# A change to a kernel

A Trainium2 kernel in raw Bass. Each change is traced through the code before it is run; then its result is given, and at the end why.

## The inputs

From the reference program:

~~~python
kernel_name = 'mk_decoder_postln_d1_seqx_r4_0a7646'
~~~

The reference program's inputs, by name, type and shape:

~~~text
x: float32 [2, 512, 256]
ctx_768: float32 [2, 1024, 192]
mask_BxS_bk0: bool [2, 512]
L0_attn_Wq: float32 [256, 256]
L0_attn_bq: float32 [256]
L0_attn_Wk: float32 [256, 256]
L0_attn_bk: float32 [256]
L0_attn_Wv: float32 [256, 256]
L0_attn_bv: float32 [256]
L0_attn_Wo: float32 [256, 256]
L0_attn_bo: float32 [256]
L0_xattn_Wq: float32 [256, 256]
L0_xattn_Wkv: float32 [512, 192]
L0_ffn_W_r: float32 [256, 256]
L0_ffn_W_k: float32 [256, 256]
L0_ffn_W_v: float32 [256, 256]
L0_ffn_mu_r: float32 [256]
L0_ffn_mu_k: float32 [256]
~~~

## The kernel

This version passes the check below. Parts that the changes do not touch are left out, as marked.

~~~python
from contextlib import ExitStack
import concourse.bass as bass
from concourse import mybir
F32 = mybir.dt.float32
BF16 = mybir.dt.bfloat16
I32 = mybir.dt.int32
U8 = mybir.dt.uint8
ALU = mybir.AluOpType
ACT = mybir.ActivationFunctionType
AX = mybir.AxisListType.X
P = 128
B, S, D = 2, 512, 256
H, HD = 16, 16
S2, DC = 1024, 192
CC = D // P
XC = 96
QT = S // P
KB = S // P
XKB = S2 // P
HG = 4
UNITS = H // HG
PAIRS = H // 2
VW = HD + 1
EPS = 1e-5
QSCALE = float(HD) ** -0.5
Q_PARTS = (0, 0, 0, 1, 1, 2)
K_PARTS = (2, 0, 1, 0, 1, 0)
SPLIT_ROWS = HD * len(Q_PARTS)
MAX_ROW = SPLIT_ROWS
MAX_ROWS = 2 * HG
CROSS_ROWS = SPLIT_ROWS + MAX_ROWS
SELF_ROWS = CROSS_ROWS + 3
PRING = 6
SELF_A = B * PAIRS
CROSS_A = B * UNITS
# ... lines 36 to 41 stand in the diff
    last_step = max(when.values()) + 3
    def proj(w, b, halves=1):
# ... lines 44 to 74 stand in the diff
        if m is not None:
            order.append(("chain", m))
        for i in range(8):
# ... lines 78 to 93 left out
            if c is not None:
# ... lines 95 to 99 left out
                if i == 5:
                    order.append(("norm", u))
        if s == PAIRS + 2:
            order.append(("kxread", 0))
# ... lines 104 to 111 stand in the diff
    order = plan()
    items = [e for e in order if e[0] in ("proj", "val", "xval", "mean", "norm", "attnT", "wo", "x1T", "x2T", "fk",
                                          "fr", "fv")]
    nth = {e: n for n, e in enumerate(items)}
    ON_ACT = ("xval", "mean", "attnT", "x1T", "x2T", "fk", "fr")
    rank = {}
    for e in items:
# ... lines 119 to 124 stand in the diff
    split_rank = {e: sum(1 for f in splits[:split_no[e] + 1] if fast(f) == fast(e)) for e in splits}
    ctx = ExitStack()
    with ctx:
# ... lines 128 to 131 left out
        def sem(name):
            return ctx.enter_context(nc.semaphore(name))
        ops = [sb(f"ops{b}", [P, 2, H, S], BF16) for b in range(B)]
# ... lines 135 to 142 left out
        x_sb = sb("x_sb", [P, B, QT, D])
        xT_sb = sb("xT_sb", [P, B, CC, S])
        ctx_sb = sb("ctx_sb", [P, 2, S2])
        attn = sb("attn", [P, B, QT, D])
        w_qk = sb("w_qk", [P, CC, 2 * D])
        w_v, w_o, w_xq = (sb(f"w{n}", [P, CC, D]) for n in ("v", "o", "xq"))
# ... lines 149 to 154 stand in the diff
        identf = sb("identf", [P, P])
        identb = sb("identb", [P, P], BF16)
        cols_sb = sb("cols_sb", [P, 4, CC])
        bq_c, bk_c, mur_c, muk_c = (cols_sb[:, n, :] for n in range(4))
# ... lines 159 to 167 left out
        mv = sb("mv", [P, QT, 2])
        ve = sb("ve", [P, QT])
        rstd = sb("rstd", [P, QT])
        nhalf = sb("nhalf", [P, QT])
# ... lines 172 to 177 left out
        count_i = sb("count_i", [1, B], I32)
# ... lines 179 to 182 left out
        xrd = sb("xrd", [P, HG])
        cmax = sb("cmax", [P, HG])
        tile_att, tile_rare, tile_sel = w_v, bv_r[:, :], bo_r[:, :]
# ... lines 186 to 199 stand in the diff
        psT = ps("psT", [P, 2, S], BF16)
        psN = ps("psN", [P, 2, S])
# ... lines 202 to 204 left out
        in_qk, in_ident, in_v, in_ctx, in_late, in_mask, in_ffn = (
            sem(n) for n in ("in_qk", "in_ident", "in_v", "in_ctx", "in_late", "in_mask", "in_ffn"))
        in_const = [sem(f"in_const{b}") for b in range(B)]
        init_done = sem("init_done")
        INIT = 7
        bank_full = sem("bank_full")
        dve_emptied, act_emptied = sem("dve_emptied"), sem("act_emptied")
        dve_split, pool_split = sem("dve_split"), sem("pool_split")
        scr_written = [sem(f"scr_written{n}") for n in range(2)]
# ... lines 214 to 219 stand in the diff
        b_full, exp_done = sem("b_full"), sem("exp_done")
        c_done, outT_ready = sem("c_done"), sem("outT_ready")
        var_ready, rstd_ready, ln_done = sem("var_ready"), sem("rstd_ready"), sem("ln_done")
        residual, filled = sem("residual"), sem("filled")
        dve_step, pool_step = sem("dve_step"), sem("pool_step")
        count_ready = sem("count_ready")
        passed = sem("passed")
        gate = [sem(f"gate{b}") for b in range(B)]
        rare_over = [sem(f"rare_over{b}") for b in range(B)]
        X = [{n: sem(f"x{n}{b}") for n in ("a_full", "a_max", "max2", "parts", "turned", "rows", "b_full", "exp", "c_done",
# ... lines 230 to 237 stand in the diff
            eng.wait_ge(act_emptied if e[0] in ON_ACT else dve_emptied, rank[e])
        def wait_split(eng, e):
            eng.wait_ge(dve_split if fast(e) else pool_split, split_rank[e])
        def wait_written(eng, k):
            eng.wait_ge(scr_written[k % 2], 16 * 3 * (k // 2 + 1))
# ... lines 243 to 245 left out
        for s in range(UNITS + 2):
            for i in range(8):
# ... lines 248 to 251 left out
                if i == 3:
                    if s >= 2:
                        job += [("O", s - 2), ("norm", s - 2)]
                    if 1 <= s <= UNITS:
                        job.append(("M", s - 1))
                if i >= 4 and 1 <= s <= UNITS:
# ... lines 258 to 276 stand in the diff
        @block.sync
        def _(sp):
            def load(dst, src, s):
                sp.dma_start(dst, src).then_inc(s, 16)
            def wide(w):
                return w.rearrange("(c p) n -> p c n", p=P)
            def stacked(w, b, dc):
                return scr[w][b, dc].rearrange("g d h t -> (g d) h t")
# ... lines 285 to 287 left out
            load(w_v[:, :, :], wide(wv), in_v)
            load(bv_r[:, :], bv.rearrange("(a n) -> a n", a=1).broadcast_to([P, D]), in_v)
            load(xT_sb[:, 1, :, :], xT[1].rearrange("(c p) t -> p c t", p=P), in_v)
# ... lines 291 to 297 stand in the diff
                    wait_split(sp, e)
                    places = scr[w][b, dc].rearrange("g d h t -> (d h) g t")
                    for j in range(3):
# ... lines 301 to 303 left out
                        sp.dma_start(dst, parts[:, k % 2, j, :].unsqueeze(1).broadcast_to([P, dst.shape[1], S]))\
                          .then_inc(scr_written[k % 2], 16)
                    if w == "k":
# ... lines 307 to 313 stand in the diff
                elif e[0] == "kxread":
                    b = e[1]
                    last = split_no[("proj", "x", b, CC - 1, 1)]
                    wait_written(sp, last)
                    wait_written(sp, last - 1)
                    sp.wait_ge(b_full, 8 * PAIRS * (b + 1))
# ... lines 320 to 322 left out
                elif e[0] == "qxread":
                    b = e[1]
                    last = split_no[("proj", "c", b, CC - 1, 0)]
                    wait_written(sp, last)
                    wait_written(sp, last - 1)
                    for dc in range(CC):
                        load(qx[b][0:SPLIT_ROWS, 8 * dc:8 * dc + 8, :], stacked("c", b, dc)[:, :, LAST * P:S], qx_in[b])
                    if b == B - 1:
                        sp.wait_ge(c_done, SELF_U)
                        for dst, src in ((w_k2, wkT), (w_r, wrT), (w_v2, wvT)):
                            load(dst, wide(src), in_ffn)
                elif e[0] == "rare":
# ... lines 335 to 346 stand in the diff
            def step(ins):
                steps[0] += 1
                ins.then_inc(pool_step, 1)
                pool.wait_ge(pool_step, steps[0])
            pool.memset(mparts[:, :, :, :, :], 0.0).then_inc(init_done, 1)
            pool.memset(vs[:, :, :, :, HD:VW], 1.0).then_inc(init_done, 1)
            pool.memset(v_cross[:, :, :, :, HD:VW], 1.0).then_inc(init_done, 1)
# ... lines 354 to 360 stand in the diff
                        ins = pool.tensor_tensor(x_sb[:, b, q, :], x_sb[:, b, q, :], bo_r[:, :], ALU.add)
                    ins.then_inc(residual, 1)
                elif e[0] == "proj" and not fast(e):
                    k = split_no[e]
                    pool.wait_ge(dve_emptied, rank[e])
# ... lines 366 to 369 left out
                    step(pool.tensor_tensor(v, v, pt[:, 0, :], ALU.subtract))
                    step(pool.tensor_copy(pt[:, 1, :], v))
# ... lines 372 to 379 stand in the diff
                        for f in job:
                            if f[0] == "M":
                                g = f[1]
                                pool.wait_ge(X[b]["max2"], at("max2", g + 1))
                                if g >= 1:
                                    pool.wait_ge(X[b]["turned"], at("turned", g))
                                pool.tensor_tensor(xparts[:, :, 0], xmax[:, :], minus[:, :], ALU.mult)\
                                    .then_inc(X[b]["parts"], 1)
                                pool.wait_ge(X[b]["parts"], at("parts", 3 * g + 1))
# ... lines 389 to 394 left out
        def _(act):
# ... lines 396 to 403 left out
            act.dma_start(x_sb[:, 0, :, :], x[0].rearrange("(q p) d -> p q d", p=P)).then_inc(in_late, 16)
            act.dma_start(x_sb[:, 1, :, :], x[1].rearrange("(q p) d -> p q d", p=P)).then_inc(in_late, 16)
            act.dma_start(bo_r[:, :], bo.rearrange("(a n) -> a n", a=1).broadcast_to([P, D])).then_inc(in_late, 16)
            act.dma_start(w_o[:, :, :], wo.rearrange("(c p) n -> p c n", p=P)).then_inc(in_late, 16)
            act.dma_start(w_xq[:, :, :], xwqT.rearrange("(c p) n -> p c n", p=P)).then_inc(in_late, 16)
            act.wait_ge(in_ident, 16)
# ... lines 410 to 415 stand in the diff
                    if a < SELF_A:
                        head = 2 * a + i // 4
                        if i % 4 == 0 and head >= PRING:
                            act.wait_ge(c_done, (head - PRING) // HG + 1)
# ... lines 420 to 441 left out
                elif kind == "O":
# ... lines 443 to 447 left out
                    act.activation(outT[:, 0:w], psC[:, 0:w], ACT.Copy).then_inc(outT_ready, 1)
                elif kind in ON_ACT:
                    act.wait_ge(bank_full, nth[e] + 1)
                    bk_ = bank(e)
                    if kind == "xval":
                        _, b, i = e
                        for j in range(2):
                            ins = act.activation(v_cross[:, b, 2 * i + j, :, 0:HD],
# ... lines 456 to 468 stand in the diff
                    act.wait_ge(bank_full, nth[("attnT", b, CC - 1)] + 1)
                    wait_emptied(act, ("mean", b))
# ... lines 471 to 484 stand in the diff
                        for f in job:
                            if f[0] == "B":
                                _, g, i = f
                                act.wait_ge(X[b]["b_full"], at("b_full", 8 * g + i + 1))
                                if g >= 1 and i == 0:
                                    act.wait_ge(X[b]["c_done"], at("c_done", g))
                                act.activation(pcross[:, RARE, i // 2, 4 * (i % 2):4 * (i % 2) + 4, :]
                                               .rearrange("p k t -> p (k t)"), psB[:, i % 2, :], ACT.Exp)\
                                   .then_inc(X[b]["exp"], 1)
# ... lines 494 to 500 stand in the diff
                                g = f[1]
                                act.wait_ge(X[b]["c_done"], at("c_done", g + 1))
                                if g >= 1:
                                    act.wait_ge(X[b]["n_full"], at("n_full", g))
                                act.activation(outT[:, 0:P], psC[:, 0:P], ACT.Copy).then_inc(X[b]["outT"], 1)
        @block.vector
        def _(dve):
            steps = [0]
            def step(ins):
                steps[0] += 1
                ins.then_inc(dve_step, 1)
                dve.wait_ge(dve_step, steps[0])
            dve.memset(psC[:, :], 0.0).then_inc(init_done, 1)
            for at_e, e in enumerate(order):
                kind = e[0]
                if e == ("A", 0, 0):
# ... lines 517 to 521 left out
                    step(dve.tensor_reduce(behind[0:1, :], live[0:1, :, :], AX, ALU.max))
                    dve.tensor_scalar(count_i[0:1, :], behind[0:1, :], 0.0, None, ALU.add).then_inc(count_ready, 1)
# ... lines 524 to 529 stand in the diff
                    if i == 0 and a >= 2:
                        dve.wait_ge(max_parts, a - 1)
                    dve.wait_ge(a_full, n + 1)
                    dve.tensor_reduce(mx[:, a % 2, i:i + 1], psA[:, n % 2, :], AX, ALU.max).then_inc(a_max, 1)
# ... lines 534 to 552 left out
                elif kind == "ctxsum":
# ... lines 554 to 556 left out
                    if b:
                        dve.wait_ge(bank_full, nth[("mean", 0)] + 1)
# ... lines 559 to 567 stand in the diff
                    if kind == "proj":
                        _, w, b, dc, half = e
# ... lines 570 to 588 left out
                    elif kind == "val":
                        _, b, half = e
                        dve.wait_ge(in_v, 16 * 3)
                        for j in range(2):
                            ins = dve.tensor_tensor(vs[:, b, 2 * half + j, :, 0:HD],
# ... lines 594 to 596 left out
                    elif kind == "norm":
# ... lines 598 to 604 left out
                        for q in range(tiles):
                            dst = attn[:, b, q, :] if u < SELF_U else tile_att[:, b, :]
                            ins = dve.tensor_tensor(
                                dst[:, 64 * g:64 * g + 64].rearrange("p (j d) -> p j d", j=HG),
                                turned[:, q, :, 0:HD], rden[:, q, :].unsqueeze(2).broadcast_to([P, HG, HD]), ALU.mult)
                        ins.then_inc(dve_emptied, 1)
                    elif kind == "wo":
                        _, b, half = e
                        dve.wait_ge(residual, b + 1)
# ... lines 614 to 649 stand in the diff
                elif kind == "select":
                    b = e[1]
                    dve.wait_ge(filled, b + 1)
                    wait_emptied(dve, ("norm", SELF_U + UNITS * b + UNITS - 1))
# ... lines 654 to 666 stand in the diff
                    def settle():
                        done = order[:at_e]
                        def count(k):
# ... lines 670 to 676 left out
                    for t, at in rare_tiles(dve, b, settle):
                        for f in job:
                            if f[0] == "A":
                                _, g, i = f
# ... lines 681 to 701 left out
                        dve.wait_ge(X[b]["n_done"], at("n_done", 2 * UNITS))
                        dve.memset(gate_pad[:, :], 0.0)
                        dve.tensor_copy(mcur[:, :], mask_q[:, b, bass.ts(t, 1)]).then_inc(X[b]["n_done"], 1)
                        dve.tensor_copy(tile_sel, meanv[:, b, :]).then_inc(X[b]["n_done"], 1)
                        dve.wait_ge(X[b]["n_done"], at("n_done", 2 * UNITS + 2))
                        dve.memset(gate_pad[:, :], 0.0)
                        dve.copy_predicated(tile_sel, mcur[:, :].broadcast_to([P, D]), tile_rare)\
                           .then_inc(X[b]["n_done"], 1)
# ... lines 710 to 718 stand in the diff
                bk_ = bank(e)
                for c0, c1, pairs in terms:
# ... lines 721 to 737 stand in the diff
                    _, w, b, dc, half = e
                    if w == "x":
# ... lines 740 to 743 left out
                    if w == "c":
                        pe.wait_ge(in_late, 16 * 5)
                        wait_emptied(pe, ("x1T", b, CC - 1))
                        wt = w_xq[:, :, :]
                    else:
# ... lines 749 to 751 left out
                        wt = w_qk[:, :, 0:D] if w == "q" else w_qk[:, :, D:2 * D]
# ... lines 753 to 759 stand in the diff
                    project(e, [(j * D, j * D + D, [(ctx_sb[0:XC, c, (2 * i + j) * P:(2 * i + j + 1) * P],
                                                     w_kv[:, c, D:2 * D]) for c in range(2)]) for j in range(2)])
# ... lines 762 to 768 left out
                elif kind == "attnT":
                    _, b, dc = e
                    wait_emptied(pe, ("norm", UNITS * b + UNITS - 1))
                    turn(e, [attn[:, b, q, dc * P:dc * P + P] for q in range(QT)])
# ... lines 773 to 794 stand in the diff
                    if n >= 2:
# ... lines 796 to 802 left out
                    else:
                        b, g = cross(a)
                        h, half = HG * g + i // 2, i % 2
# ... lines 806 to 820 left out
                elif kind == "B":
                    _, a, i = e
# ... lines 823 to 839 left out
                elif kind == "C":
                    _, u, kb = e
# ... lines 842 to 857 left out
                    if kb == blocks - 1:
# ... lines 859 to 874 stand in the diff
                                g = f[1]
                                pe.wait_ge(X[b]["parts"], at("parts", 3 * (g + 1)))
                                if g:
                                    pe.wait_ge(X[b]["rows"], at("rows", g))
                                pe.transpose(psT[0:MAX_ROWS, 0, 0:P], xparts[:, :, :].rearrange("p j c -> p (j c)"),
                                             identb[:, :]).then_inc(X[b]["turned"], 1)
                            elif f[0] == "B":
                                _, g, i = f
                                if i == 0:
                                    pe.wait_ge(X[b]["rows"], at("rows", g + 1))
                                if 8 * g + i >= 2:
                                    pe.wait_ge(X[b]["exp"], at("exp", 8 * g + i - 1))
                                h = HG * g + i // 2
                                for k in range(4):
# ... lines 889 to 895 stand in the diff
                                if kb == 0:
                                    pe.wait_ge(X[b]["exp"], at("exp", 8 * (g + 1)))
                                    if g:
                                        pe.wait_ge(X[b]["outT"], at("outT", g))
# ... lines 900 to 911 left out
def kernel(**inputs):
# ... lines 913 to 926 left out
    hi = term.astype(ml_dtypes.bfloat16)
# ... lines 928 to 952 left out
~~~

## The check

Each version is built for the chip and then run in the instruction-level simulator with its race detector on. The run must end, and the outputs must be finite and agree with the reference within bounds. A version can fail by a data race, a semaphore race, a deadlock, NaN or inf, wrong values, a read of memory that it has not written, or a refusal by the build. The simulator fills memory that was never written with NaN and refuses most reads of bytes that still belong to an earlier tile.

## Change 1, to the kernel above

~~~diff
--- before.py
+++ after.py
@@ -36,6 +36,11 @@
 SELF_U = B * UNITS
 LAST = QT - 1
 M_AT = 2
+PARTS = ((0, LAST), (LAST, QT), (0, QT))
+ALL = 2
+def by_bank(part):
+    lo, hi = PARTS[part]
+    return [(q, min(q + 2, hi)) for q in range(lo, hi, 2)]
 def plan():
     at_step = list(range(SELF_A + UNITS)) + [None, None] + list(range(SELF_A + UNITS, SELF_A + CROSS_A))
     when = {a: s for s, a in enumerate(at_step) if a is not None}
@@ -44,31 +49,50 @@
         return [("proj", w, b, dc, half) for dc in range(CC) for half in range(halves)]
     def two(kind, b):
         return [(kind, b, n) for n in range(2)]
+    def x2T(b, part):
+        return [("x2T", b, part, cc) for cc in range(CC)]
+    def fk(b, part):
+        return [("fk", b, part, dc) for dc in range(CC)]
+    def fr(b, part):
+        return [("fr", b, part, n) for n in range(len(by_bank(part)))]
+    def fv(b, part):
+        return [("fv",) + e[1:] for e in fr(b, part)]
     xval = [[("xval", b, n) for n in range(XKB // 2)] for b in range(B)]
     q, k, px = ([proj(w, b, n) for b in range(B)] for w, n in (("q", 1), ("k", 1), ("x", 2)))
     order = [q[0][0], k[0][0], q[0][1]] + two("val", 0) + xval[0] + [k[0][1]]
     first = when[SELF_A - 1] + 3
+    after = first + 1
+    cross1 = when[SELF_A + UNITS]
     placed = {
-        1: {2: [q[1][0]], 6: [k[1][0]]},
-        2: {1: [("bias", 0), ("bias", 1)], 5: [q[1][1]]},
-        3: {2: [k[1][1]], 6: [px[0][0]]},
-        5: {2: [px[0][1]], 6: [px[0][2]]},
-        7: {2: [px[0][3]], 4: [("ctxsum", 0)], 5: [("val", 1, 0)], 7: [("mean", 0)]},
-        8: {3: [("ctxsum", 1)]},
-        9: {2: [("val", 1, 1)], 4: [px[1][0]], 6: [xval[1][0]]},
-        first - 7: {1: two("attnT", 0), 5: two("wo", 0)},
-        first - 6: {1: [("lnA", 1, 0)], 5: [("lnB", 1, 0), px[1][1]]},
-        first - 5: {1: two("x1T", 0), 5: proj("c", 0), 7: [("qxread", 0)]},
-        first - 4: {1: [("fill", 0)], 5: [px[1][2]]},
-        first - 3: {2: [px[1][3]], 4: [xval[1][1]], 6: [xval[1][2]]},
-        first - 1: {2: [xval[1][3]], 6: [("mean", 1)]},
-        first + 1: {0: two("attnT", 1), 3: two("wo", 1), 5: [("lnA", 1, 1)]},
-        first + 2: {0: [("lnB", 1, 1)], 1: two("x1T", 1), 4: proj("c", 1), 5: [("qxread", 1)]},
-        first + 3: {1: [("fill", 1)]},
-        first + 4: {6: [("select", 0), ("rare", 0)], 7: [("lnA", 2, 0)]},
-        first + 5: {2: [("lnB", 2, 0)], 4: two("x2T", 0), 5: [("mixA", 0)], 7: [("mixB", 0)]},
-        first + 6: {1: two("fk", 0), 4: two("fr", 0), 7: [("fv", 0, 0)]},
-        first + 7: {1: [("fv", 0, 1)], 2: [("lnA", 3, 0)], 6: [("lnB", 3, 0)]},
+        1: {3: [q[1][0]]},
+        2: {1: [("bias", 0), ("bias", 1)], 3: [k[1][0]]},
+        3: {3: [px[0][0]]},
+        4: {3: [px[0][1]]},
+        5: {3: [px[0][2]], 6: [("val", 1, 0)]},
+        6: {3: [px[0][3]]},
+        7: {2: [("ctxsum", 0)], 3: [("val", 1, 1)], 5: [("mean", 0), ("ctxload", 1)]},
+        8: {3: [q[1][1]]},
+        9: {3: [k[1][1]]},
+        10: {3: [("ctxsum", 1), px[1][0]]},
+        11: {1: two("attnT", 0), 3: [xval[1][0]], 5: two("wo", 0)},
+        12: {1: [("lnA", 1, 0, ALL)], 3: [px[1][1]], 5: [("lnB", 1, 0, ALL)]},
+        13: {1: two("x1T", 0), 5: proj("c", 0), 7: [("qxread", 0)]},
+        14: {1: [("fill", 0)], 5: [px[1][2]]},
+        15: {3: [px[1][3]], 6: [xval[1][1]]},
+        17: {3: [xval[1][2]], 6: [xval[1][3]]},
+        first: {5: [("mean", 1)]},
+        after: {0: [("rare", 0)], 1: two("attnT", 1), 3: two("wo", 1), 4: [("lnA", 1, 1, ALL)], 6: [("lnB", 1, 1, ALL)]},
+        after + 1: {0: two("x1T", 1), 2: proj("c", 1), 3: [("qxread", 1)], 4: [("lnA", 2, 0, 0)],
+                    6: [("lnB", 2, 0, 0)], 7: x2T(0, 0)},
+        after + 2: {0: [("mixA", 0, 0)], 1: [("fill", 1)], 3: [("mixB", 0, 0)], 4: fk(0, 0), 5: [fr(0, 0)[0]],
+                    6: [fr(0, 0)[1]], 7: [("rare", 1)]},
+        cross1: {0: [("lnA", 2, 1, 0)], 1: [fv(0, 0)[0]], 2: [fv(0, 0)[1], ("lnB", 2, 1, 0)], 4: x2T(1, 0),
+                 5: [("mixA", 1, 0)], 6: [("select", 0), ("lnA", 2, 0, 1)], 7: [("lnB", 2, 0, 1)]},
+        cross1 + 1: {0: [("mixB", 1, 0)], 2: fk(1, 0), 3: x2T(0, 1), 4: [fr(1, 0)[0], ("mixA", 0, 1)], 5: [fr(1, 0)[1]],
+                     7: [("mixB", 0, 1)]},
+        cross1 + 2: {0: fk(0, 1), 2: fr(0, 1), 4: [fv(1, 0)[0]], 5: [fv(1, 0)[1]], 6: fv(0, 1)},
+        cross1 + 3: {0: [("lnA", 3, 0, 0)], 2: [("lnB", 3, 0, 0)], 4: [("lnA", 3, 0, 1)], 6: [("lnB", 3, 0, 1)]},
+        cross1 + 4: {0: [("lnA", 3, 1, 0)], 3: [("lnB", 3, 1, 0)]},
     }
     for s in range(last_step + 1):
         m = next((a for a in when if when[a] == s - 1), None)
@@ -104,8 +128,8 @@
         if s == when[SELF_A - 1] + 2:
             order.append(("kxread", 1))
     b = B - 1
-    order += [("select", b), ("rare", b), ("lnA", 2, b), ("lnB", 2, b)] + two("x2T", b) + [("mixA", b), ("mixB", b)]
-    order += two("fk", b) + two("fr", b) + two("fv", b) + [("lnA", 3, b), ("lnB", 3, b)]
+    order += [("select", b), ("lnA", 2, b, 1), ("lnB", 2, b, 1)] + x2T(b, 1) + [("mixA", b, 1), ("mixB", b, 1)]
+    order += fk(b, 1) + fr(b, 1) + fv(b, 1) + [("lnA", 3, b, 1), ("lnB", 3, b, 1)]
     return order
 def decoder_layer(nc, x, xT, ctxT, mask, wqk, cols, wv, bv, wo, bo, xwqT, xwkvT, wrT, wkT, wvT, k_rows, q_rows, ident,
                   out):
@@ -119,6 +143,8 @@
         rank[e] = sum(1 for f in items[:nth[e] + 1] if (f[0] in ON_ACT) == (e[0] in ON_ACT))
     splits = [e for e in items if e[0] == "proj"]
     split_no = {e: k for k, e in enumerate(splits)}
+    mixB_no = {e: n for n, e in enumerate(e for e in order if e[0] == "mixB")}
+    fk_no = {e: n + 1 for n, e in enumerate(e for e in order if e[0] == "fk")}
     ln_no = {e[1:]: n + 1 for n, e in enumerate(e for e in order if e[0] == "lnA")}
     def fast(e):
         return e[1] == "c" or e in splits[:2]
@@ -149,6 +175,7 @@
         w_kv = sb("w_kv", [XC, 2, 2 * D])
         qx0 = sb("qx0", [P, H, P], BF16)
         qx = [qx0[:, :, :], w_qk[:, :, :].rearrange("p c n -> p (c n)").bitcast(BF16).rearrange("p (h t) -> p h t", h=H)]
+        qrare = qx[::-1]
         q32 = sb("q32", [P, 2, S])
         parts = sb("parts", [P, 2, 3, S], BF16)
         outT = sb("outT", [P, S])
@@ -186,14 +213,9 @@
         mcur = sb("mcur", [P, 1], U8)
         gate_pad = sb("gate_pad", [P, 1])
         w_r, w_k2, w_v2 = (v_self[:, n * CC * D:(n + 1) * CC * D].rearrange("p (c d) -> p c d", c=CC) for n in range(3))
-        room = ops[0][:, :, :, :].rearrange("p a h t -> p (a h t)").bitcast(F32)
-        cursor = [0]
-        def in_room(t):
-            n = B * CC * t
-            a = room[:, cursor[0]:cursor[0] + n].rearrange("p (b c t) -> p b c t", b=B, c=CC)
-            cursor[0] += n
-            return a
-        x2T, xr, xk = in_room(S + 1), in_room(S), in_room(S)
+        rooms = [ctx_sb[:, :, :].rearrange("p a t -> p (a t)"),
+                 ops[0][:, :, :, :].rearrange("p a h t -> p (a h t)").bitcast(F32)]
+        xr, xk = ([a[:, n * CC * S:(n + 1) * CC * S].rearrange("p (c t) -> p c t", c=CC) for a in rooms] for n in range(2))
         psA = ps("psA", [P, 2, S])
         psB = ps("psB", [P, 2, S])
         psC = ps("psC", [P, S])
@@ -214,6 +236,7 @@
         rows_in = [[sem(f"rows_in{b}{dc}") for dc in range(CC)] for b in range(B)]
         kx_in = [sem(f"kx_in{b}") for b in range(B)]
         qx_in = [sem(f"qx_in{b}") for b in range(B)]
+        qrare_in = [sem(f"qrare_in{b}") for b in range(B)]
         csum_ready = sem("csum_ready")
         a_full, a_max = sem("a_full"), sem("a_max")
         max_parts, max_turned, max_rows = sem("max_parts"), sem("max_turned"), sem("max_rows")
@@ -230,8 +253,8 @@
                                            "outT", "n_full", "n_done")} for b in range(B)]
         XTOT = {"a_full": 32, "a_max": 32, "parts": 12, "max2": 4, "turned": 4, "rows": 4, "b_full": 32, "exp": 32, "c_done": 4,
                 "outT": 4, "n_full": 4, "n_done": 11, "qx": 16 * CC}
-        om_ready, pad_ready, mix_prev, mix_done, squared, stored = (
-            sem(n) for n in ("om_ready", "pad_ready", "mix_prev", "mix_done", "squared", "stored"))
+        om_ready, first_ready, mix_prev, mix_done, squared, stored = (
+            sem(n) for n in ("om_ready", "first_ready", "mix_prev", "mix_done", "squared", "stored"))
         def bank(e):
             return psN[:, nth[e] % 2, :]
         def wait_emptied(eng, e):
@@ -258,19 +281,21 @@
                     job.append(("B", s - 1, i - 4))
             if 1 <= s <= UNITS:
                 job += [("B", s - 1, i) for i in range(4, 8)]
-        def rare_tiles(eng, b, first=None):
+        counts = {}
+        def load_counts(eng):
             eng.wait_ge(count_ready, 1)
-            count = eng.value_load(count_i[0:1, b:b + 1], min_val=0, max_val=QT - 1)
+            counts[eng] = [eng.value_load(count_i[0:1, b:b + 1], min_val=0, max_val=QT - 1) for b in range(B)]
+        def rare_tiles(eng, b, ahead=lambda: None):
+            count = counts[eng][b]
             with eng.If(count > 0):
-                if first:
-                    first()
+                ahead()
                 with eng.Fori(0, count) as n:
                     def at(name, c):
                         return n * XTOT[name] + c
                     eng.wait_ge(gate[b], n + 1)
                     eng.sem_inc(passed, 1)
                     yield (LAST - 1) - n, at
-                if first:
+                if eng is nc.vector:
                     eng.memset(gate_pad[:, :], 0.0).then_inc(rare_over[b], 1)
                 eng.wait_ge(rare_over[b], 1)
         block = ctx.enter_context(nc.Block())
@@ -291,7 +316,9 @@
             load(ctx_sb[0:XC, :, :], ctxT[0].rearrange("(c p) t -> p c t", p=XC), in_ctx)
             load(w_kv[:, :, :], xwkvT.rearrange("(c p) n -> p c n", p=XC), in_ctx)
             for e in order:
-                if e[0] == "proj":
+                if e == ("A", 0, 0):
+                    load_counts(sp)
+                elif e[0] == "proj":
                     _, w, b, dc, half = e
                     k = split_no[e]
                     cut = slice(half * S, half * S + S)
@@ -307,7 +334,7 @@
                         for op, split in ((0, k - 1), (1, k)):
                             wait_written(sp, split)
                             load(ops[b][0:SPLIT_ROWS, op, 8 * dc:8 * dc + 8, :], stacked("qk"[op], b, dc), rows_in[b][dc])
-                elif e == ("ctxsum", 1):
+                elif e == ("ctxload", 1):
                     sp.wait_ge(bank_full, nth[("mean", 0)] + 1)
                     sp.wait_ge(csum_ready, 1)
                     load(ctx_sb[0:XC, :, :], ctxT[1].rearrange("(c p) t -> p c t", p=XC), in_ctx)
@@ -335,12 +362,14 @@
                     b = e[1]
                     for t, at in rare_tiles(sp, b):
                         for dc in range(CC):
-                            load(qx[b][0:SPLIT_ROWS, 8 * dc:8 * dc + 8, :], stacked("c", b, dc)[:, :, bass.ts(t, P)],
-                                 qx_in[b])
+                            load(qrare[b][0:SPLIT_ROWS, 8 * dc:8 * dc + 8, :], stacked("c", b, dc)[:, :, bass.ts(t, P)],
+                                 qrare_in[b])
                 elif e[0] == "lnB" and e[1] == 3:
+                    _, _, b, part = e
+                    lo, hi = PARTS[part]
                     sp.wait_ge(ln_done, ln_no[e[1:]])
-                    load(out[e[2]].rearrange("(q p) d -> p q d", p=P), x_sb[:, e[2], :, :], stored)
-            sp.wait_ge(stored, 16 * B)
+                    load(out[b].rearrange("(q p) d -> p q d", p=P)[:, lo:hi, :], x_sb[:, b, lo:hi, :], stored)
+            sp.wait_ge(stored, 16 * B * 2)
         @block.gpsimd
         def _(pool):
             steps = [0]
@@ -354,7 +383,9 @@
             pool.memset(minus[:, :], -1.0).then_inc(init_done, 1)
             pool.memset(nhalf[:, :], -0.5).then_inc(init_done, 1)
             for e in order:
-                if e[0] == "bias":
+                if e == ("A", 0, 0):
+                    load_counts(pool)
+                elif e[0] == "bias":
                     b = e[1]
                     pool.wait_ge(in_late, 16 * 5)
                     for q in range(QT):
@@ -372,8 +403,9 @@
                     pool.tensor_tensor(pt[:, 2, :], v, pt[:, 1, :], ALU.subtract).then_inc(pool_split, 1)
                 elif e[0] == "lnA":
                     pool.wait_ge(init_done, INIT)
+                    lo, hi = PARTS[e[3]]
                     pool.wait_ge(var_ready, ln_no[e[1:]])
-                    pool.tensor_tensor(rstd[:, :], ve[:, :], nhalf[:, :], ALU.pow).then_inc(rstd_ready, 1)
+                    pool.tensor_tensor(rstd[:, lo:hi], ve[:, lo:hi], nhalf[:, lo:hi], ALU.pow).then_inc(rstd_ready, 1)
                 elif e[0] == "rare":
                     b = e[1]
                     for t, at in rare_tiles(pool, b):
@@ -410,6 +442,8 @@
             act.activation(identb[:, :], identf[:, :], ACT.Copy).then_inc(init_done, 1)
             for e in order:
                 kind = e[0]
+                if e == ("A", 0, 0):
+                    load_counts(act)
                 if kind == "B":
                     _, a, i = e
                     n = 8 * a + i
@@ -456,13 +490,17 @@
                                                  bk_[:, j * D:j * D + D].rearrange("p (h d) -> p h d", h=H), ACT.Copy)
                     elif kind == "mean":
                         ins = act.activation(meanv[:, e[1], :], bk_[:, 0:D], ACT.Copy)
-                    elif kind == "x2T":
-                        ins = act.activation(x2T[:, e[1], e[2], 1:S + 1], bk_, ACT.Copy)
                     elif kind == "fr":
-                        ins = act.activation(attn[:, e[1], 2 * e[2]:2 * e[2] + 2, :].rearrange("p q d -> p (q d)"), bk_,
-                                             ACT.Tanh, scale=0.5)
+                        lo, hi = by_bank(e[2])[e[3]]
+                        ins = act.activation(attn[:, e[1], lo:hi, :].rearrange("p q d -> p (q d)"),
+                                             bk_[:, 0:(hi - lo) * D], ACT.Tanh, scale=0.5)
+                    elif kind in ("x2T", "fk"):
+                        _, b, part, c = e
+                        lo, hi = PARTS[part]
+                        ins = act.activation(xT_sb[:, b, c, lo * P:hi * P], bk_[:, 0:(hi - lo) * P],
+                                             ACT.Relu if kind == "fk" else ACT.Copy)
                     else:
-                        ins = act.activation(xT_sb[:, e[1], e[2], :], bk_, ACT.Relu if kind == "fk" else ACT.Copy)
+                        ins = act.activation(xT_sb[:, e[1], e[2], :], bk_, ACT.Copy)
                     ins.then_inc(act_emptied, 1)
                 elif kind == "fill":
                     b = e[1]
@@ -471,14 +509,14 @@
                     act.activation(attn[:, b, :, :], meanv[:, b, :].unsqueeze(1).broadcast_to([P, QT, D]), ACT.Copy)\
                        .then_inc(filled, 1)
                 elif kind == "mixA":
-                    b = e[1]
-                    wait_emptied(act, ("x2T", b, CC - 1))
+                    _, b, part = e
+                    lo, hi = PARTS[part][0] * P, min(PARTS[part][1] * P, S - 1)
+                    wait_emptied(act, ("x2T", b, part, CC - 1))
                     act.wait_ge(om_ready, 2)
-                    act.wait_ge(pad_ready, 1)
                     for om, mixed in ((om_k, xk), (om_r, xr)):
                         for cc in range(CC):
-                            act.activation(mixed[:, b, cc, :], x2T[:, b, cc, 0:S], ACT.Copy, scale=om[:, cc:cc + 1])\
-                               .then_inc(mix_prev, 1)
+                            act.activation(mixed[b][:, cc, lo + 1:hi + 1], xT_sb[:, b, cc, lo:hi], ACT.Copy,
+                                           scale=om[:, cc:cc + 1]).then_inc(mix_prev, 1)
                 elif kind == "rare":
                     b = e[1]
                     for t, at in rare_tiles(act, b):
@@ -494,7 +532,7 @@
                             elif f[0] == "M":
                                 g = f[1]
                                 act.wait_ge(X[b]["turned"], at("turned", g + 1))
-                                act.activation(qx[b][MAX_ROW:CROSS_ROWS, HG * g:HG * g + HG, :],
+                                act.activation(qrare[b][MAX_ROW:CROSS_ROWS, HG * g:HG * g + HG, :],
                                                psT[0:MAX_ROWS, 0, 0:P].unsqueeze(1).broadcast_to([MAX_ROWS, HG, P]),
                                                ACT.Copy).then_inc(X[b]["rows"], 1)
                             elif f[0] == "O":
@@ -524,6 +562,7 @@
                     dve.wait_ge(in_qk, 16 * 3)
                     dve.tensor_scalar(om_r[:, :], mur_c, -1.0, 1.0, ALU.mult, ALU.add).then_inc(om_ready, 1)
                     dve.tensor_scalar(om_k[:, :], muk_c, -1.0, 1.0, ALU.mult, ALU.add).then_inc(om_ready, 1)
+                    load_counts(dve)
                 if kind == "A":
                     _, a, i = e
                     n = 8 * a + i
@@ -559,9 +598,11 @@
                     dve.tensor_scalar(csum_r[:, :, :], csum[:, :].unsqueeze(2).broadcast_to([XC, 2, P]), 1.0 / S2,
                                       None, ALU.mult).then_inc(csum_ready, 1)
                 elif kind == "fk":
+                    _, b, part, dc = e
+                    lo, hi = PARTS[part]
                     wait_emptied(dve, e)
-                    act_ = xT_sb[:, e[1], e[2], :]
-                    dve.tensor_tensor(act_, act_, act_, ALU.mult).then_inc(squared, 1)
+                    k_act = xT_sb[:, b, dc, lo * P:hi * P]
+                    dve.tensor_tensor(k_act, k_act, k_act, ALU.mult).then_inc(squared, 1)
                 elif kind in ("proj", "val", "norm", "wo", "fv"):
                     dve.wait_ge(bank_full, nth[e] + 1)
                     bk_ = bank(e)
@@ -614,36 +655,37 @@
                         r = x_sb[:, b, 2 * half:2 * half + 2, :].rearrange("p q d -> p (q d)")
                         dve.tensor_tensor(r, bk_, r, ALU.add).then_inc(dve_emptied, 1)
                     else:
-                        _, b, half = e
-                        wait_emptied(dve, ("fr", b, half))
-                        sl = attn[:, b, 2 * half:2 * half + 2, :].rearrange("p q d -> p (q d)")
-                        dve.scalar_tensor_tensor(out=sl, in0=sl, scalar=1.0, in1=bk_, op0=ALU.add, op1=ALU.mult)\
-                           .then_inc(dve_emptied, 1)
+                        _, b, part, n = e
+                        lo, hi = by_bank(part)[n]
+                        wait_emptied(dve, ("fr",) + e[1:])
+                        gated = attn[:, b, lo:hi, :].rearrange("p q d -> p (q d)")
+                        dve.scalar_tensor_tensor(out=gated, in0=gated, scalar=1.0, in1=bk_[:, 0:(hi - lo) * D],
+                                                 op0=ALU.add, op1=ALU.mult).then_inc(dve_emptied, 1)
                         wait_emptied(dve, e)
-                        r = x_sb[:, b, 2 * half:2 * half + 2, :].rearrange("p q d -> p (q d)")
-                        step(dve.scalar_tensor_tensor(out=r, in0=sl, scalar=0.5, in1=r, op0=ALU.mult, op1=ALU.add))
+                        r = x_sb[:, b, lo:hi, :].rearrange("p q d -> p (q d)")
+                        step(dve.scalar_tensor_tensor(out=r, in0=gated, scalar=0.5, in1=r, op0=ALU.mult, op1=ALU.add))
                 elif kind == "lnA":
-                    _, which, b = e
-                    n = ln_no[e[1:]]
+                    _, which, b, part = e
+                    n, (lo, hi) = ln_no[e[1:]], PARTS[part]
                     if which == 1:
                         wait_emptied(dve, ("wo", b, 1))
                     if which == 2:
                         dve.wait_ge(filled, b + 1)
-                        step(dve.tensor_tensor(x_sb[:, b, :, :], x_sb[:, b, :, :], attn[:, b, :, :], ALU.add))
+                        step(dve.tensor_tensor(x_sb[:, b, lo:hi, :], x_sb[:, b, lo:hi, :], attn[:, b, lo:hi, :], ALU.add))
                     if n > 1:
                         dve.wait_ge(ln_done, n - 1)
-                    for q in range(QT):
+                    for q in range(lo, hi):
                         ins = dve.bn_stats(stats[:, q, :], x_sb[:, b, q, :])
                     step(ins)
-                    for q in range(QT):
+                    for q in range(lo, hi):
                         ins = dve.bn_aggr(mv[:, q, :], stats[:, q, :])
                     step(ins)
-                    dve.tensor_scalar(ve[:, :], mv[:, :, 1], EPS, None, ALU.add).then_inc(var_ready, 1)
+                    dve.tensor_scalar(ve[:, lo:hi], mv[:, lo:hi, 1], EPS, None, ALU.add).then_inc(var_ready, 1)
                 elif kind == "lnB":
-                    _, which, b = e
-                    n = ln_no[e[1:]]
-                    dve.wait_ge(rstd_ready, n)
-                    for q in range(QT):
+                    _, which, b, part = e
+                    lo, hi = PARTS[part]
+                    dve.wait_ge(rstd_ready, ln_no[e[1:]])
+                    for q in range(lo, hi):
                         ins = dve.tensor_scalar(x_sb[:, b, q, :], x_sb[:, b, q, :], mv[:, q, 0:1], rstd[:, q:q + 1],
                                                 ALU.subtract, ALU.mult)
                     ins.then_inc(ln_done, 1)
@@ -654,13 +696,18 @@
                     step(dve.copy_predicated(attn[:, b, LAST, :], mask_q[:, b, LAST:QT].broadcast_to([P, D]),
                                              tile_att[:, b, :]))
                 elif kind == "mixB":
-                    b = e[1]
-                    wait_emptied(dve, ("x2T", b, CC - 1))
-                    for m, (mu, mixed) in enumerate(((muk_c, xk), (mur_c, xr))):
+                    _, b, part = e
+                    lo, hi = PARTS[part][0] * P, PARTS[part][1] * P
+                    mixes = ((muk_c, xk), (mur_c, xr))
+                    if part == 0:
+                        for mu, mixed in mixes:
+                            dve.memset(mixed[b][:, :, 0:1], 0.0).then_inc(first_ready, 1)
+                        dve.wait_ge(first_ready, 2 * (b + 1))
+                    for m, (mu, mixed) in enumerate(mixes):
                         for cc in range(CC):
-                            dve.wait_ge(mix_prev, 4 * b + 2 * m + cc + 1)
-                            dve.scalar_tensor_tensor(out=mixed[:, b, cc, :], in0=x2T[:, b, cc, 1:S + 1],
-                                                     scalar=mu[:, cc:cc + 1], in1=mixed[:, b, cc, :],
+                            dve.wait_ge(mix_prev, 4 * mixB_no[e] + 2 * m + cc + 1)
+                            dve.scalar_tensor_tensor(out=mixed[b][:, cc, lo:hi], in0=xT_sb[:, b, cc, lo:hi],
+                                                     scalar=mu[:, cc:cc + 1], in1=mixed[b][:, cc, lo:hi],
                                                      op0=ALU.mult, op1=ALU.add).then_inc(mix_done, 1)
                 elif kind == "rare":
                     b = e[1]
@@ -710,9 +757,6 @@
                         dve.wait_ge(X[b]["n_done"], at("n_done", 2 * UNITS + 3))
                         dve.tensor_copy(attn[:, b, bass.ts(t, 1), :].rearrange("p a d -> p (a d)"), tile_sel)\
                            .then_inc(gate[b], 1)
-                    if b == 0:
-                        dve.wait_ge(b_full, 8 * (SELF_A + UNITS))
-                        dve.memset(x2T[:, :, :, 0:1], 0.0).then_inc(pad_ready, 1)
         @block.tensor
         def _(pe):
             def project(e, terms):
@@ -721,17 +765,21 @@
                     for n, (l, r) in enumerate(pairs):
                         ins = pe.matmul(bk_[:, c0:c1], l, r, start=(n == 0), stop=(n == len(pairs) - 1))
                 ins.then_inc(bank_full, 1)
-            def by_tile(e, source, w):
-                half = e[2]
-                project(e, [(j * D, j * D + D, [(source(c, slice((2 * half + j) * P, (2 * half + j + 1) * P)), w[:, c, :])
-                                                for c in range(CC)]) for j in range(2)])
+            def by_tile(e, lo, hi, source, w):
+                project(e, [(j * D, j * D + D, [(source(c, slice((lo + j) * P, (lo + j + 1) * P)), w[:, c, :])
+                                                for c in range(CC)]) for j in range(hi - lo)])
             def turn(e, sources):
                 bk_ = bank(e)
                 for q, src in enumerate(sources):
                     ins = pe.transpose(bk_[:, q * P:q * P + P], src, identf[:, :])
                 ins.then_inc(bank_full, 1)
+            def rare_ready(b):
+                pe.wait_ge(kx_in[b], 16 * 2 * CC)
+                wait_emptied(pe, ("xval", b, XKB // 2 - 1))
             for e in order:
                 kind = e[0]
+                if e == ("A", 0, 0):
+                    load_counts(pe)
                 if e in nth and nth[e] >= 2:
                     wait_emptied(pe, items[nth[e] - 2])
                 if kind == "proj":
@@ -753,7 +801,7 @@
                     project(e, [(0, S, [(wt[:, c, dc * P:dc * P + P], xT_sb[:, b, c, :]) for c in range(CC)])])
                 elif kind == "val":
                     pe.wait_ge(in_v, 16 * 3)
-                    by_tile(e, lambda c, t: xT_sb[:, e[1], c, t], w_v)
+                    by_tile(e, 2 * e[2], 2 * e[2] + 2, lambda c, t: xT_sb[:, e[1], c, t], w_v)
                 elif kind == "xval":
                     _, b, i = e
                     pe.wait_ge(in_ctx, 16 * (2 + b))
@@ -773,22 +821,30 @@
                 elif kind == "wo":
                     pe.wait_ge(in_late, 16 * 5)
                     wait_emptied(pe, ("attnT", e[1], CC - 1))
-                    by_tile(e, lambda c, t: xT_sb[:, e[1], c, t], w_o)
-                elif kind in ("x1T", "x2T"):
+                    by_tile(e, 2 * e[2], 2 * e[2] + 2, lambda c, t: xT_sb[:, e[1], c, t], w_o)
+                elif kind == "x1T":
                     _, b, dc = e
-                    pe.wait_ge(ln_done, ln_no[(1 if kind == "x1T" else 2, b)])
+                    pe.wait_ge(ln_done, ln_no[(1, b, ALL)])
                     turn(e, [x_sb[:, b, q, dc * P:dc * P + P] for q in range(QT)])
+                elif kind == "x2T":
+                    _, b, part, cc = e
+                    pe.wait_ge(ln_done, ln_no[(2, b, part)])
+                    turn(e, [x_sb[:, b, q, cc * P:cc * P + P] for q in range(*PARTS[part])])
                 elif kind == "fk":
-                    _, b, dc = e
+                    _, b, part, dc = e
+                    lo, hi = PARTS[part]
                     pe.wait_ge(in_ffn, 16 * 3)
-                    pe.wait_ge(mix_done, 4 * b + 2)
-                    project(e, [(0, S, [(w_k2[:, c, dc * P:dc * P + P], xk[:, b, c, :]) for c in range(CC)])])
+                    pe.wait_ge(mix_done, 4 * mixB_no[("mixB", b, part)] + 2)
+                    project(e, [(0, (hi - lo) * P, [(w_k2[:, c, dc * P:dc * P + P], xk[b][:, c, lo * P:hi * P])
+                                                    for c in range(CC)])])
                 elif kind == "fr":
-                    pe.wait_ge(mix_done, 4 * e[1] + 4)
-                    by_tile(e, lambda c, t: xr[:, e[1], c, t], w_r)
+                    _, b, part, n = e
+                    pe.wait_ge(mix_done, 4 * mixB_no[("mixB", b, part)] + 4)
+                    by_tile(e, *by_bank(part)[n], lambda c, t: xr[b][:, c, t], w_r)
                 elif kind == "fv":
-                    pe.wait_ge(squared, CC * (e[1] + 1))
-                    by_tile(e, lambda c, t: xT_sb[:, e[1], c, t], w_v2)
+                    _, b, part, n = e
+                    pe.wait_ge(squared, fk_no[("fk", b, part, CC - 1)])
+                    by_tile(e, *by_bank(part)[n], lambda c, t: xT_sb[:, b, c, t], w_v2)
                 elif kind == "A":
                     _, a, i = e
                     n = 8 * a + i
@@ -859,16 +915,16 @@
                         ins.then_inc(c_done, 1)
                 elif kind == "rare":
                     b = e[1]
-                    for t, at in rare_tiles(pe, b):
+                    for t, at in rare_tiles(pe, b, lambda: rare_ready(b)):
                         for f in job:
                             if f[0] == "A":
                                 _, g, i = f
                                 if g == 0 and i == 0:
-                                    pe.wait_ge(qx_in[b], at("qx", 16 * 2 * CC))
+                                    pe.wait_ge(qrare_in[b], at("qx", 16 * CC))
                                 if 8 * g + i >= 2:
                                     pe.wait_ge(X[b]["a_max"], at("a_max", 8 * g + i - 1))
                                 h = HG * g + i // 2
-                                pe.matmul(psA[:, i % 2, :], qx[b][0:SPLIT_ROWS, h, :],
+                                pe.matmul(psA[:, i % 2, :], qrare[b][0:SPLIT_ROWS, h, :],
                                           kx[b][0:SPLIT_ROWS, h, (i % 2) * S:(i % 2) * S + S], start=True, stop=True)\
                                   .then_inc(X[b]["a_full"], 1)
                             elif f[0] == "M":
@@ -889,7 +945,7 @@
                                     kb = 4 * (i % 2) + k
                                     ins = pe.matmul(psB[:, i % 2, k * P:k * P + P],
                                                     kx[b][0:CROSS_ROWS, h, kb * P:kb * P + P],
-                                                    qx[b][0:CROSS_ROWS, h, :], start=True, stop=True)
+                                                    qrare[b][0:CROSS_ROWS, h, :], start=True, stop=True)
                                 ins.then_inc(X[b]["b_full"], 1)
                             elif f[0] == "C":
                                 _, g, kb = f
~~~

### Trace

**Step 1. Inventory, in diff order.**
- `PARTS`, `ALL`, `by_bank`: token ranges of tiles 0..2, 3, or 0..3.
- `plan()`: new placement. `x2T`, `fk`, `fr`, `fv`, `lnA`, `lnB`, `mixA`, `mixB` get a part; `ctxload` is new; `rare` moves to steps 19 and 21.
- `mixB_no`, `fk_no`: counts for waits.
- `qrare = qx[::-1]`, with semaphores `qrare_in`.
- `x2T` buffer removed; `xr`, `xk` for b=0 lie in `ctx_sb`, for b=1 in `ops[0]`.
- `pad_ready` becomes `first_ready`.
- `load_counts` per engine; `rare_tiles` uses `ahead`.
- SP: `ctxload` triggers the second context load; output stored in parts, final wait `16 * B * 2`.
- Pool: `rstd`, `ve` sliced.
- ACT: `x2T` and `fk` both write `xT_sb`; `mixA` reads `xT_sb` and writes shifted columns.
- DVE: `fk`, `fv`, `lnA`, `lnB`, `mixB` by part; the old pad memset is gone.
- PE: `by_tile(lo, hi)`, `rare_ready`, parts everywhere, new `mix_done` thresholds.

**Step 2. Steps of the plan.** `SELF_A` = 16 and `UNITS` = 4, so units 0..19 sit at steps 0..19 and 20..23 at steps 22..25. Then `first` = 18, `after` = 19, `cross1` = 22, `last_step` = 28. The dictionary keys 1..15, 17, 18, 19, 20, 21, 22..26 are distinct, so no entry is overwritten.

**Step 3. Split order.** The SP load after a `k` projection takes `k - 1` as its `q`. Splits run q00, k00, q01, k01, q10, k10, four x of b=0, q11, k11, x of b=1. Each k still follows its q. `kxread` 0 comes at the end of step 10, with later splits of the same parity already issued. Could their DMA increments fill its threshold early? SP has already executed `wait_written(sp, split)` for q11 and k11, the next two splits, and those full totals cover the older ones. Closed.

**Step 4. Context buffer.** x of b=0 ends at step 6 and `mean` 0 stands before `ctxload` in slot 7:5. SP waits `bank_full` for `mean` 0 and `csum_ready` 1, so all readers of the first context are done. The last context matmul is `xval` (1,3) at step 17. `xr[0]` and `xk[0]` are first written at step 21, by ACT, which has emptied that `xval`, and by the DVE memset, after DVE waited `bank_full` for `wo` 1. Sizes: `ctx_sb` has 2 × 1024 = 2048 words per partition, and xr and xk take 1024 each. Closed.

**Step 5. `ops[0]` for b=1.** It holds 2 × 16 × 512 bf16 = 8192 fp32 words, so 2048 fit. It still holds `kx[0]` for the cross units of b=0, the last being unit 19. `mixA` (1,0) is at 22:5, after ACT's exps of that unit, and the memset is at 23:0, after DVE waited `bank_full` for `fv` at step 22. Rare 0 ran at step 19. No conflict is seen in the printed order.

**Step 6. Rare loops.** `qrare[0]` is the `w_qk` memory, whose last projection is at step 9; `qxread` 1 fills it at step 20, after rare 0. `qrare[1]` is `qx0`, used by the main cross of b=0 until step 21, and rare 1 comes at 21:7 behind the gate. One tile loads CC DMAs of 16, matching `at("qx", 16 * CC)` with `XTOT["qx"]` = 32. The body of `settle` is partly left out. `if eng is nc.vector` depends on block engines being the same objects; the printed lines do not decide it.

**Step 7. Shifted mixing.** Part 0 has lo = 0, hi = 384: `mixA` writes columns 1..384 from 0..383, and the memset supplies column 0. Part 1 has lo = 384, hi = min(512, 511) = 511: it writes 385..511 from 384..510. Column 384 came from part 0. Every column of 0..511 is written once, before any `mixB` read, because four `mix_prev` increments per part match `4 * mixB_no[e] + 2 * m + cc + 1`.

**Step 8. Who overwrites the source of the mixing?** The old source was the private `x2T` buffer. It is now `xT_sb[:, b, cc, lo:hi]`, read by DVE four times per part: xk cc 0, xk cc 1, xr cc 0, xr cc 1, each with `.then_inc(mix_done, 1)`. ACT's `fk` result goes to `xT_sb[:, b, c, lo * P:hi * P]` with `ACT.Relu`, the very same bytes.

Does anything hold that write behind the xr reads? Take the final part, `mixB` (1,1), then `fk` (1,1,0), adjacent in the order. `mixB_no` = 3. PE waits `mix_done` for 4·3 + 2 = 14, which is both xk mixes only. It also waits for `items[nth[e] - 2]`, which is `x2T` (1,1,0), emptied by ACT before the mixing. `in_ffn` was satisfied long before. The matmul then increments `bank_full`.

ACT's branch waits only `bank_full, nth[e] + 1` and writes `xT_sb[:, 1, 0, 384:512]`. At that time `mix_done` may be 14, and DVE's third mix, `in0=xT_sb[:, b, 0, 384:512]` for xr, need not have started. ACT has no wait for `mix_done` 15 or 16.

**Step 9. Is there an indirect order?** ACT's own `mixA` supplied `mix_prev` before, which orders ACT towards DVE and not back. The DVE `fk` square waits for ACT's emptying, again the wrong direction. PE's wait for `mix_done` 16 sits in `fr`, after both `fk` items. `fk` (1,1,1) needs only `wait_emptied` of `x2T` (1,1,1), so the xr cc 1 read is open too. In mid-pipeline parts an `a_max` wait may happen to order it, but the tail has no A work. In the old code the threshold of 2 was enough, since `fk` wrote `xT_sb` while the mixes read `x2T`. The engines run independent instruction streams joined only by semaphores, as the Trainium skill's architecture overview states, so the write and read are unordered.

**Step 10. Remaining places.** `by_bank` gives (0,2), (2,3) and (3,4), so the indices `[0]`, `[1]` exist for part 0 and one item for part 1. `fv` waits `fk_no` of its last dc, correct with interleaved parts. Stores: 4 × 16 = 64 = `16 * B * 2`. `ln_no` keys carry the part, and `(1, b, ALL)` exists. `first_ready` waits 2 and then 4, matching two memsets per b. No deadlock is seen.

**Step 11. Forecast.** The certain fault is the write-after-read between ACT's `fk` Relu into `xT_sb` and DVE's xr mix from it, unordered on every schedule at the tail. Values may well come out right by timing, since the fp32 matmuls delay the write, but the race detector should flag the pair. The hidden lines carry smaller doubts that do not displace it.

Verdict before the run: it fails with a data race (chance of passing: 10 in 100).

### Result

The version failed with a data race.

~~~text
RaceCondition: Single-core race (core 0)
WRITE(xT_sb) without proper synchronization with prior op READ(xT_sb) which is DVE instruction #361, but this WRITE is only synchronized with DVE instructions through #360.
Prior Instruction I-2648 : DVE TensorScalarPtr wait:S[mix_prev]>=3 out=[dt.float32@ctx_sb_set:[[2048, 128], [1, 384]]] in=[dt.float32@xT_sb_set:[[2048, 128], [1, 384]], dt.float32@cols_sb_set+4:[[8, 128], [1, 1]], dt.float32@ctx_sb_set:[[2048, 128], [1, 384]]] op0=AluOpType.mult reverse0=False op1=AluOpType.add reverse1=False apply_transpose=False is_tensor_scalar_addr=False is_scalar_tensor_tensor=True is_tensor_tensor_scan=False negate_second_output=False  update:S[mix_done]++1
Current Instruction I-1299 : ACT Activation wait:S[bank_full]>=59 out=[dt.float32@xT_sb_set:[[2048, 128], [1, 384]]] in=[dt.float32@psN_set:[[1024, 128], [1, 384]], 0, 1, 0] func=ActivationFunctionType.Relu  update:S[act_emptied]++1
~~~

## Trying a fix

Step 8 found this fault. Here it is `fk` (0,0,0): #360 is the second xk mix, the count of 2; #361, `mix_prev` 3, is the xr mix of cc 0. Waiting for 4 before `fk` orders both Relu writes behind both xr reads.

~~~diff
--- before.py
+++ after.py
@@ -835,5 +835,5 @@
                     lo, hi = PARTS[part]
                     pe.wait_ge(in_ffn, 16 * 3)
-                    pe.wait_ge(mix_done, 4 * mixB_no[("mixB", b, part)] + 2)
+                    pe.wait_ge(mix_done, 4 * mixB_no[("mixB", b, part)] + 4)
                     project(e, [(0, (hi - lo) * P, [(w_k2[:, c, dc * P:dc * P + P], xk[b][:, c, lo * P:hi * P])
                                                     for c in range(CC)])])
~~~

DVE gives four `mix_done` increments per part, all before its own `fk` entries, so PE's wait can be met and brings no cycle. PE's `bank_full` then carries all four mixes to ACT, for both dc of every part. The remaining risk is a second fault behind the first, in the moved rare loops or the reused `ctx_sb` and `ops[0]`, whose lines are partly left out. Chance of passing: 77 in 100.

The patched version passed the check.

The run confirms the patch in the simulator with its race detector; it was not run on a chip. The patch cures the fault but orders more than needed: the `fk` matmul reads `xk` and not `xr`, yet now waits for the xr mixes and gives up that overlap. A wait for the same count in ACT, before the Relu into `xT_sb`, would hold the overwrite and what ACT has behind it, but not the matmul. In `fr`, the same `mix_done` wait is now redundant.

## Why change 1 failed

The deciding rule is that engines are ordered only by semaphores: the Trainium skill's architecture overview calls unsynced access to the same memory a real hazard. Before the change the mixes read the private `x2T` buffer while `fk` wrote `xT_sb`, so the threshold of 2 sufficed. A chip is exposed too; whether bytes would be spoiled depends on timing, not run.

The trace in hindsight. The trace's forecast was right. Step 8 decided it, working on the tail pair, part (1,1); the message reports part (0,0), the same mechanism.

Step 7 is false in "Every column of 0..511 is written once, before any `mixB` read": `mixB` (0,0) reads columns 0..383 before `mixA` (0,1) writes 385..511, and this is harmless. Step 3's list of the splits is incomplete: it leaves out the c projections, and those of b=0 at step 13 fall between the x projections of b=1 at steps 12 and 14. Its argument for `kxread` 0 at step 10 does not depend on them.

Step 9's doubt that an `a_max` wait "may happen to order it" is settled for part (0,0): it does not. Steps 5 and 6 lean on left-out lines for `kx` and `settle`. The pass of the patched version settles those doubts only for that simulator run, and the printed lines do not show whether a rare loop ran in it. Step 11's remark that the values may well come out right is a guess about timing, not run.

To carry over. When a change merges a private source buffer into one that a later stage overwrites, recheck each partial-count wait before that overwrite: the waits ahead of the overwrite, direct or through another engine, must together cover every read of the overwritten bytes by another engine, not just the producers of the next matmul's operands.
